# Transformer decoder layer: self-attention, cross-attention, top-two routed experts, normalisation

A Trainium2 kernel in raw Bass, and a series of changes to it. Each change is traced through the code, then its result is given.

The kernel runs five instruction streams over fixed SBUF offsets, where later phases reuse the bytes of earlier ones, and semaphores order the streams against each other. Queries and keys are split into BF16 parts and stacked in `qst` and `kst`, with rows that subtract each row's maximum, so PE produces scores ready for ACT's exponential. Cross-attention repeats this per batch with `k2st`, while SP loads the expert weights `wexp` over the stacks that are finished. DVE then routes each token to two experts, and Pool writes token numbers and weights into `metas`. In the expert phase SP loads 39 tiles of `metas`, Pool gathers rows of `x2d`, PE, ACT and DVE run the two products, and Pool adds the results into `acc`, which is normalised at the end.

## The inputs

The reference program's inputs, by name, type and shape:

~~~text
x: float32 [4, 512, 256]
ctx_1024: float32 [4, 64, 256]
L0_attn_w_q: float32 [256, 256]
L0_attn_w_k: float32 [256, 256]
L0_attn_w_v: float32 [256, 256]
L0_attn_w_o: float32 [256, 256]
L0_xattn_wq: float32 [256, 256]
L0_xattn_bq: float32 [256]
L0_xattn_wk: float32 [256, 256]
L0_xattn_bk: float32 [256]
L0_xattn_wv: float32 [256, 256]
L0_xattn_bv: float32 [256]
L0_xattn_wo: float32 [256, 256]
L0_xattn_bo: float32 [256]
L0_ffn_router_w: float32 [8, 256]
L0_ffn_w1: float32 [8, 1024, 256]
L0_ffn_w2: float32 [8, 256, 1024]
~~~

## The kernel

This version passes the check below. Parts that the changes do not touch are left out, as marked.

~~~python
from contextlib import ExitStack
import concourse.bass as bass
from concourse import mybir
F32 = mybir.dt.float32
BF16 = mybir.dt.bfloat16
I32 = mybir.dt.int32
U32 = mybir.dt.uint32
ALU = mybir.AluOpType
ACT = mybir.ActivationFunctionType
AX = mybir.AxisListType
P = 128
NB, S, D = 4, 512, 256
H, HD = 16, 16
SC = 64
T = NB * S
NT = T // P
QT = S // P
KD = D // P
NE, FF = 8, 1024
KF = FF // P
HG = 4
NU = H // HG
VW = 32
SCALE = HD ** -0.5
EPS = 1e-5
Q_PART = (0, 0, 1, 1, 0, 2)
K_PART = (0, 1, 0, 1, 2, 0)
ROWS = HD * len(Q_PART)
MROWS = ROWS + 3
M3W = 96
CAP = T // P
NSLOT = (2 * T) // P + NE - 1
PAD_BLOCK = NE * CAP
NO_TOKEN = 2 * T
def decoder_layer(nc, x, xT, ctxT, wqT, wkT, wvT, woT, xwq, xbq, xwk, xbk, xwv, xbv, xwo, xbo,
                  rwT, w1T, w2T, out, dbg=None):
    ctx = ExitStack()
    KB = 1024
    BASE = 16512
    R_CONST = BASE
    R_Q = R_CONST + 11 * KB + 768
    R_K = R_Q + 64 * KB
    R_V = R_K + 64 * KB
    R_O = R_V + 16 * KB
    R_P = R_O + 32 * KB
    R_END = R_P + 20 * KB
    assert R_END <= nc.sbuf_usable_end, (R_END, nc.sbuf_usable_end)
    place = {}
    def sb(name, cols, dt, region, rows=P):
        width = cols * (2 if dt == BF16 else 4)
        at = place.get(region, region)
        place[region] = at + (width + 31) // 32 * 32
        return nc.alloc_sbuf_tensor_at(name, [rows, cols], dt, offset=at)
    def sem(name):
        return ctx.enter_context(nc.semaphore(name))
    def ds(start, n):
        return slice(start, start + n) if isinstance(start, int) else bass.ds(start, n)
    identf = sb("identf", P, F32, R_CONST)
    identb = sb("identb", P, BF16, R_CONST)
    onesrc = sb("onesrc", 512, BF16, R_CONST, 3)
    one = sb("one", 1, F32, R_CONST)
    halves = sb("halves", NT, F32, R_CONST)
    ltri = sb("ltri", P, BF16, R_CONST)
# ... lines 64 to 81 left out
    pick = [sb(f"pick{k}", QT * NE, F32, R_CONST) for k in range(2)]
    cum = sb("cum", (QT + 1) * NE, F32, R_CONST)
    cumb = sb("cumb", QT * NE, BF16, R_CONST)
    pos = sb("pos", QT * NE, F32, R_CONST)
    slotf = [sb(f"slotf{k}", QT, F32, R_CONST) for k in range(2)]
    slot = [sb(f"slot{k}", QT, U32, R_CONST) for k in range(2)]
    cnt = sb("cnt", NE, F32, R_CONST, 1)
    ntile = sb("ntile", NE, F32, R_CONST, 1)
    spare = sb("spare", NE, F32, R_CONST, 1)
    ends = sb("ends", NE, F32, R_CONST, 1)
    wide = sb("wide", NSLOT * NE, F32, R_CONST, 1)
    wide2 = sb("wide2", NSLOT * NE, F32, R_CONST, 1)
    planf = [sb(f"planf{i}", NSLOT, F32, R_CONST, 1) for i in range(3)]
    plan = [sb(f"plan{i}", NSLOT, I32, R_CONST, 1) for i in range(2)]
    nmx = [sb(f"nmx{i}", HG * QT, F32, R_CONST) for i in range(2)]
    mres = [sb(f"mres{i}", HG * QT, F32, R_CONST) for i in range(2)]
    m3 = [sb(f"m3_{i}", M3W, BF16, R_CONST) for i in range(2)]
    mT = [sb(f"mT{i}", P, BF16, R_CONST, 3 * HG * QT) for i in range(2)]
    assert place[R_CONST] <= R_Q
    qst = sb("qst", NB * H * S, BF16, R_Q, MROWS)
    kst = sb("kst", NB * H * S, BF16, R_K, MROWS)
    vall = sb("vall", NT * D, F32, R_V)
    parts = [sb(f"parts{i}", KD * 3 * S, BF16, R_O) for i in range(2)]
    tmp = [sb(f"tmp{i}", KD * S, F32, R_O) for i in range(2)]
    wq_s = sb("wq_s", KD * D, F32, R_P)
    wk_s = sb("wk_s", KD * D, F32, R_P)
    wv_s = sb("wv_s", KD * D, F32, R_P)
    xTb = [sb(f"xTb{b}", KD * S, F32, (R_O, R_P)[b % 2]) for b in range(NB)]
    place[R_O] = R_O
    place[R_P] = R_P
    oT = sb("oT", NB * NU * S, F32, R_O)
    probs = [sb(f"probs{i}", S, F32, R_P) for i in range(8)]
    vu = [sb(f"vu{i}", QT * HG * VW, F32, R_P) for i in range(2)]
    wn = D * KD
    place[R_V] = R_V
    xr = sb("xr", NT * D, F32, R_V)
    place[R_P] = R_P
    wo_s = sb("wo_s", wn, F32, R_P)
    xwk_s = sb("xwk_s", wn, F32, R_P)
# ... lines 121 to 130 left out
    X_REG = R_K
    place[X_REG] = X_REG
    k2st = sb("k2st", H * NB * SC, BF16, X_REG, MROWS)
    v2all = sb("v2all", NB * D, F32, X_REG, SC)
# ... lines 135 to 143 left out
    mT2 = sb("mT2", 2 * P, BF16, X_REG, 3 * 8 * QT)
    assert place[X_REG] <= R_K + 48 * KB
    Y_REG = R_K + 48 * KB
    osb = [sb(f"osb{i}", D, F32, Y_REG) for i in range(2)]
# ... lines 148 to 154 left out
    rstd = sb("rstd", QT, F32, Y_REG)
    assert place[Y_REG] <= R_K + 64 * KB
    EW = KD * FF + KF * D
    place[R_Q] = R_Q
    wexp = sb("wexp", NE * EW, F32, R_Q)
    place[R_O] = R_O
    hid = sb("hid", FF, F32, R_O)
    hidT = sb("hidT", FF, F32, R_O)
    xt = [sb(f"xt{i}", D, F32, R_O) for i in range(2)]
    xtT = sb("xtT", D, F32, R_O)
    yw = [sb(f"yw{i}", D, F32, R_O) for i in range(2)]
    mt = [sb(f"mt{i}", 2, F32, R_O) for i in range(4)]
    fst = [sb(f"fst{i}", 6, F32, R_O) for i in range(NT)]
# ... lines 168 to 170 left out
    ps = ctx.enter_context(nc.psum_tensor("ps", [P, 8, 512], F32))
    scr = [nc.dram_tensor(f"scr{n}", [NB, D, 3, S], BF16).ap() for n in "qk"]
    scr2 = nc.dram_tensor("scr_q2", [NB, D, 3, S], BF16).ap()
    scrk2 = nc.dram_tensor("scr_k2", [D, 3, NB * SC], BF16).ap()
    x2d = nc.dram_tensor("x2d", [T, D], F32).ap()
    acc = nc.dram_tensor("acc", [T, D], F32).ap()
    metas = nc.dram_tensor("metas", [(PAD_BLOCK + 1) * P, 2], F32).ap()
# ... lines 178 to 186 left out
    s_v2 = sem("v2_ready")
    s_v2u = sem("v2_batch_ready")
    s_bq4 = sem("bq_scaled")
    s_fill = sem("constants_step")
    s_tp1 = [sem(f"o_turned_{n}") for n in range(2)]
    s_rec = [sem(f"sum_inverse_{n}") for n in range(2)]
# ... lines 193 to 207 left out
    s_q2st = sem("q2_parts_stored")
    s_q2l = sem("q2_stack_loaded")
    s_m2r = sem("max2_scores_ready")
    s_m2f = sem("max2_scores_used")
# ... lines 212 to 220 left out
    s_xb = sem("bias_added")
    s_x2 = [sem("x2_stored"), sem("acc_stored")]
    s_lg = sem("logits_ready")
    s_lgc = sem("logits_copied")
# ... lines 225 to 233 left out
    s_planned = sem("plan_ready")
    s_we = sem("expert_weights_loaded")
    s_mt = [sem(f"meta_loaded_{n}") for n in range(4)]
    s_g = [sem(f"x_gathered_{n}") for n in range(2)]
    s_tpx = sem("tile_x_turned")
    s_xtT = sem("tile_x_copied")
# ... lines 240 to 254 left out
    s_ident = sem("ident_ready")
    s_const = sem("const_ready")
    s_proj = sem("proj_ready")
    s_p1 = sem("part1_ready")
# ... lines 259 to 266 left out
    s_mfree = sem("max_scores_used")
    s_msplit = sem("max_split_step")
    s_m3 = sem("max_parts_ready")
    s_mrow = [sem("max_rows_even_loaded"), sem("max_rows_odd_loaded")]
# ... lines 271 to 275 left out
    def bank(n, k=1):
        return ps[:, n:n + k, :].rearrange("p a b -> p (a b)")
    FILLED = 16
    RT = 30
    SEL_STEP = 20
    POS_STEP = 26
    block = ctx.enter_context(nc.Block())
    def max_tile(w, k):
        return k if isinstance(w, int) and w == 0 else 9 * w - 1 + k + k // 4
    def max_turned(w, last=False):
        return 9 * w + (8 if last else 12)
    def tile_slot(j, k, first=False):
        return 2 * (k % 2 if first else (j + 1 + k + k // 4) % 2)
    def proj_bank(b, which):
        return 4 + 2 * ((3 * b + which) % 2)
    @block.sync
    def _(sp):
        for w_s, w in ((wq_s, wqT), (wk_s, wkT), (wv_s, wvT)):
            sp.dma_start(w_s[:, :].rearrange("p (k n) -> p k n", k=KD), w.rearrange("(k p) n -> p k n", p=P)).then_inc(s_w, 16)
        for b in range(NB):
            sp.dma_start(xTb[b][:, :].rearrange("p (k n) -> p k n", k=KD),
                         xT.rearrange("(k p) n -> p k n", p=P)[:, :, b * S:(b + 1) * S]).then_inc(s_xT[b], 16)
        sp.wait_ge(s_const, 1)
        sp.dma_start(kst[ROWS:MROWS, :].rearrange("p (a b) -> p a b", b=512),
                     onesrc[:, :].unsqueeze(1).to_broadcast([3, NB * H * S // 512, 512])).then_inc(s_ones, 16)
        sp.wait_ge(s_pad, 1)
        sp.dma_start(metas.rearrange("(p a) c -> p (a c)", p=P), pad_meta[:, :]).then_inc(s_padded, 16)
        def make_stacks(b):
# ... lines 304 to 308 left out
            for qk, stack, part in ((0, qst, Q_PART), (1, kst, K_PART)):
                sp.wait_ge(s_st[qk], 16 * (b + 1))
                for g, r in enumerate(part):
                    sp.dma_start(stack[HD * g:HD * g + HD, ds(b * H * S, H * S)].rearrange("d (h t) -> d h t", h=H),
                                 scr[qk][ds(b, 1), :, r].rearrange("b (h d) t -> d (b h) t", d=HD)).then_inc(s_stack, 16)
        def max_rows(w, j, last=False):
            sp.wait_ge(s_mfree, max_turned(w, last) + 1)
            for r in range(3):
                sp.dma_start(qst[ROWS + r:ROWS + r + 1, ds(w * HG * S, HG * S)].rearrange("p (a t) -> p a t", t=P),
                             mT[j % 2][HG * QT * r:HG * QT * (r + 1), :]).then_inc(s_mrow[j % 2], 16)
# ... lines 319 to 321 left out
        make_stacks(NB - 1)
        with sp.Fori(0, NB - 1) as b:
            for j in range(NU):
                max_rows(NU * b + j + 1, j + 1)
# ... lines 326 to 344 left out
                         scrk2[:, r].rearrange("(h d) t -> d h t", d=HD)).then_inc(s_k2, 16)
        for b in range(NB):
            sp.wait_ge(s_q2c[3], b + 1)
            sp.dma_start(scr2[ds(b, 1)].rearrange("b (m p) r t -> p (b m) (r t)", p=P),
                         parts2[:, :].rearrange("p (m a) -> p m a", m=KD)).then_inc(s_q2st, 16)
            sp.wait_ge(s_q2st, 16 * (b + 1))
            sp.wait_ge(s_q2l, 96 * b)
            for g, r in enumerate(Q_PART):
                sp.dma_start(qst[HD * g:HD * g + HD, ds(b * H * S, H * S)].rearrange("d (h t) -> d h t", h=H),
                             scr2[ds(b, 1), :, r].rearrange("b (h d) t -> d (b h) t", d=HD)).then_inc(s_q2l, 16)
        def max2_rows(b):
            sp.wait_ge(s_m2c, b + 1)
            for hh in range(2):
                for r in range(3):
                    sp.dma_start(qst[ROWS + r:ROWS + r + 1, ds(b * H * S + hh * H * S // 2, H * S // 2)]
                                 .rearrange("p (a t) -> p a t", t=P),
                                 mT2[8 * QT * r:8 * QT * (r + 1), hh * P:(hh + 1) * P]).then_inc(s_m2l, 16)
        def load_expert(e):
            if e > 0:
                sp.wait_ge(s_we, 32 * e)
            sp.dma_start(wexp[:, ds(e * EW, KD * FF)].rearrange("p (k f) -> p k f", k=KD),
                         w1T[ds(e, 1)].rearrange("e (k p) f -> p (e k) f", p=P)).then_inc(s_we, 16)
            sp.dma_start(wexp[:, ds(e * EW + KD * FF, KF * D)].rearrange("p (k n) -> p k n", k=KF),
                         w2T[ds(e, 1)].rearrange("e (k p) n -> p (e k) n", p=P)).then_inc(s_we, 16)
        max2_rows(0)
        for b in range(NB - 1):
            max2_rows(b + 1)
            sp.wait_ge(s_pv2, QT * (b + 1))
            load_expert(b)
        sp.wait_ge(s_pv2, QT * NB)
        for e in range(NB - 1, NE - 1):
            load_expert(e)
        sp.wait_ge(s_pos, NB)
        sp.wait_ge(s_x2[0], 16 * NB)
        sp.wait_ge(s_x2[1], 16 * NB)
        load_expert(NE - 1)
        sp.wait_ge(s_planned, 1)
        sp.wait_ge(s_disp, 16 * 2 * NT)
        def load_meta(t, j):
            row = sp.value_load(plan[1][0:1, ds(t, 1)], min_val=0, max_val=PAD_BLOCK * P)
            sp.dma_start(mt[j][:, :], metas[ds(row, P), :]).then_inc(s_mt[j], 16)
        for t in range(4):
            load_meta(t, t)
        with sp.Fori(0, NSLOT // 4 - 1) as i:
            for j in range(4):
                sp.wait_ge(s_sc, 16 * (4 * i + j + 1))
                load_meta(4 * i + j + 4, j)
        for t in range(NSLOT // 4 * 4, NSLOT):
            sp.wait_ge(s_sc, 16 * (t - 3))
            load_meta(t, t % 4)
        sp.wait_ge(s_sc, 16 * NSLOT)
        acc_v, out_v = (a.rearrange("(n p) d -> p n d", p=P) for a in (acc, out))
        xr_v = xr[:, :].rearrange("p (n d) -> p n d", d=D)
        for b in range(NB):
            sp.dma_start(xr_v[:, QT * b:QT * (b + 1), :], acc_v[:, QT * b:QT * (b + 1), :]).then_inc(s_fin[b], 16)
        for b in range(NB):
            sp.wait_ge(s_fn, QT * (b + 1))
            sp.dma_start(out_v[:, QT * b:QT * (b + 1), :], xr_v[:, QT * b:QT * (b + 1), :]).then_inc(s_out, 16)
        sp.wait_ge(s_out, 16 * NB)
    @block.gpsimd
    def _(pool):
        pool.memset(identf[:, :], 0.0).then_inc(s_ident, 1)
        pool.memset(onesrc[:, :], 1.0).then_inc(s_const, 1)
        pool.memset(one[:, :], 1.0).then_inc(s_const, 1)
        pool.wait_ge(s_ident, 1)
        pool.wait_ge(s_const, 2)
        pool.affine_select(out=identf[:, :], in_=identf[:, :], compare_op=ALU.not_equal, fill=1.0, base=0,
                           pattern=[[-1, P]], channel_multiplier=1).then_inc(s_ident, 1)
        pool.wait_ge(s_ident, 2)
        pool.tensor_copy(identb[:, :], identf[:, :]).then_inc(s_ident, 1)
        for i in range(2):
            pool.memset(m3[i][:, :], 0.0).then_inc(s_m3, 1)
        def copy(to, of):
            v = one[0:of.shape[0], :]
            for _ in of.shape[2:]:
                v = v.unsqueeze(1)
            return pool.tensor_tensor(to, of, v.to_broadcast(list(of.shape)), ALU.mult)
        pad_v = pad_meta[:, :].rearrange("p (a c) -> p a c", c=2)
        pool.memset(pad_v[:, :, 1], 0.0)
        pool.memset(pad_v[:, :, 0].bitcast(I32), NO_TOKEN).then_inc(s_pad, 1)
        def split_rest(b):
            for qk in range(2):
                t_v = tmp[qk][:, :].rearrange("p (m t) -> p m t", m=KD)
                p_v = parts[qk][:, :].rearrange("p (m r t) -> p m r t", m=KD, r=3)
                pool.wait_ge(s_r1, 2 * b + qk + 1)
                copy(p_v[:, :, 1, :], t_v).then_inc(s_p2, 1)
                pool.wait_ge(s_p2, 2 * b + qk + 1)
                pool.tensor_tensor(p_v[:, :, 2, :], t_v, p_v[:, :, 1, :], ALU.subtract).then_inc(s_p3, 1)
        for par in range(2):
            pool.memset(vu[par][:, :], 1.0).then_inc(s_vu, 1)
        def v_unit(u, b, j):
            pool.wait_ge(s_vu, u + 2)
            if isinstance(u, int) and u < 2:
                pass
            else:
                pool.wait_ge(s_pv, 4 * u - 4)
            copy(
                vu[j % 2][:, :].rearrange("p (t h c) -> p t h c", t=QT, h=HG)[:, :, :, 0:HD],
                vall[:, ds(b * QT * D, QT * D)].rearrange("p (t n) -> p t n", t=QT)[:, :, HG * HD * j:HG * HD * (j + 1)]
                .rearrange("p t (h d) -> p t h d", h=HG)).then_inc(s_vu, 1)
        def max_parts(w, j):
            pool.wait_ge(s_mfree, max_tile(w, 7) + 1)
            mx, rs, out3 = nmx[j % 2], mres[j % 2], m3[j % 2][:, 0:3 * HG * QT].rearrange("p (r a) -> p r a", r=3)
            if not (isinstance(w, int) and w < 2):
                pool.wait_ge(s_mready, max_turned(w - 2) + 1)
            copy(out3[:, 0, :], mx[:, :]).then_inc(s_msplit, 1)
            pool.wait_ge(s_msplit, 3 * w + 1)
            pool.tensor_tensor(rs[:, :], mx[:, :], out3[:, 0, :], ALU.subtract).then_inc(s_msplit, 1)
            pool.wait_ge(s_msplit, 3 * w + 2)
            copy(out3[:, 1, :], rs[:, :]).then_inc(s_msplit, 1)
            pool.wait_ge(s_msplit, 3 * w + 3)
            pool.tensor_tensor(out3[:, 2, :], rs[:, :], out3[:, 1, :], ALU.subtract).then_inc(s_m3, 1)
        with pool.Fori(0, NB - 1) as b:
            split_rest(b)
        max_parts(0, 0)
        split_rest(NB - 1)
        pool.wait_ge(s_vev, NB)
        v_unit(0, 0, 0)
        max_parts(1, 1)
        v_unit(1, 0, 1)
        for j in range(2, NU):
            max_parts(j, j)
            v_unit(j, 0, j)
        with pool.Fori(1, NB) as b:
            for j in range(NU):
                max_parts(NU * b + j, j)
                v_unit(NU * b + j, b, j)
        filled = [0]
        def fill(ins):
            filled[0] += 1
            ins.then_inc(s_fill, 1)
        fill(pool.memset(halves[:, :], -0.5))
        fill(pool.memset(onesb[:, :], 1.0))
        fill(pool.memset(cum[:, 0:NE], 0.0))
        for m in (ltri, lower, upper, upto):
            fill(pool.memset(m[:, :], 1.0))
        pool.wait_ge(s_fill, filled[0])
        for m, op, pattern, cm in ((ltri, ALU.is_gt, [[1, P]], -1), (lower, ALU.is_gt, [[1, NE], [-1, NE]], 0),
                                   (upper, ALU.is_ge, [[-1, NE], [1, NE]], 0), (upto, ALU.is_ge, [[1, NE], [-1, NE]], 0)):
            v = m[:, :] if len(pattern) == 1 else m[:, :].rearrange("p (e j) -> p e j", j=NE)
            fill(pool.affine_select(out=v, in_=v, compare_op=op, fill=0.0, base=0, pattern=pattern, channel_multiplier=cm))
        for m, step, n in ((first_row, T, NE), (steps, P, CAP), (numbers, 1, NSLOT)):
            fill(pool.iota(m[:, :], [[step, n]], base=0, channel_multiplier=0, allow_small_or_imprecise_dtypes=True))
        for k in range(2):
            fill(pool.iota(meta[k][:, :].bitcast(I32).rearrange("p (n c) -> p n c", c=2)[:, :, 0], [[P, NT]],
                           base=0, channel_multiplier=1))
        assert filled[0] == FILLED
        def rstd_of(ph, b):
            pool.wait_ge(s_mv[ph], QT * (b + 1))
            pool.tensor_scalar(ve[:, :], mv[:, :].rearrange("p (t c) -> p t c", c=2)[:, :, 1], EPS, None, ALU.add).then_inc(s_ve[ph], 1)
            pool.wait_ge(s_ve[ph], b + 1)
            pool.tensor_tensor(rstd[:, :], ve[:, :], halves[:, 0:QT], ALU.pow).then_inc(s_rstd[ph], 1)
        def split_q2(b):
            pool.wait_ge(s_q2c[2], b + 1)
            p_v = parts2[:, :].rearrange("p (m r t) -> p m r t", m=KD, r=3)
            pool.tensor_tensor(p_v[:, :, 2, :], q2t[:, :].rearrange("p (m t) -> p m t", m=KD), p_v[:, :, 1, :],
                               ALU.subtract).then_inc(s_q2c[3], 1)
        pool.wait_ge(s_pv, NB * NU * QT)
        pool.wait_ge(s_fill, FILLED)
        for i in range(8):
            pool.memset(probs2[i][SC:P, :], 0.0).then_inc(s_v2u, 1)
        pool.memset(v2u[SC:P, :], 0.0).then_inc(s_v2u, 1)
        pool.wait_ge(s_v2u, 9)
        pool.memset(v2u[0:SC, :], 1.0).then_inc(s_v2u, 1)
        pool.wait_ge(s_v2u, 10)
        rstd_of(0, 0)
        pool.wait_ge(s_k2c[3], 1)
        k_v = k2parts[:, :].rearrange("p (m r t) -> p m r t", m=KD, r=3)
        pool.tensor_tensor(k_v[:, :, 2, :], k2t[:, :].rearrange("p (m t) -> p m t", m=KD), k_v[:, :, 1, :],
                           ALU.subtract).then_inc(s_k2c[4], 1)
        for b in range(1, NB):
            rstd_of(0, b)
            split_q2(b - 1)
        split_q2(NB - 1)
        def max2_parts(b):
            pool.wait_ge(s_m2f, QT * (b + 1))
            pool.wait_ge(s_m2t, b)
            def v(t):
                return t[:, :].rearrange("p (g a) -> p g a", g=2)
            out3 = m32[:, :].rearrange("p (g r a) -> p g r a", g=2, r=3)
            copy(out3[:, :, 0, :], v(nmx2)).then_inc(s_m2s, 1)
            pool.wait_ge(s_m2s, 3 * b + 1)
            pool.tensor_tensor(v(mres2), v(nmx2), out3[:, :, 0, :], ALU.subtract).then_inc(s_m2s, 1)
            pool.wait_ge(s_m2s, 3 * b + 2)
            copy(out3[:, :, 1, :], v(mres2)).then_inc(s_m2s, 1)
            pool.wait_ge(s_m2s, 3 * b + 3)
            pool.tensor_tensor(out3[:, :, 2, :], v(mres2), out3[:, :, 1, :], ALU.subtract).then_inc(s_m2p, 1)
        def v2_batch(b):
            pool.wait_ge(s_pv2, QT * b)
            copy(v2u[0:SC, :].rearrange("p (h c) -> p h c", c=VW)[:, :, 0:HD],
                             v2all[:, ds(b * D, D)].rearrange("p (h d) -> p h d", d=HD)).then_inc(s_v2u, 1)
        def add_bias(b):
            v = xr[:, ds(b * QT * D, QT * D)].rearrange("p (t n) -> p t n", t=QT)
            pool.tensor_tensor(v, v, bo_s[:, :].unsqueeze(1).to_broadcast([P, QT, D]), ALU.add).then_inc(s_xb, 1)
        pool.wait_ge(s_v2, 1)
        pool.wait_ge(s_v2u, 10)
        pool.wait_ge(s_late, 16 * 11)
        pool.wait_ge(s_tp3[0], 2 * NB)
        max2_parts(0)
        v2_batch(0)
        add_bias(0)
        with pool.Fori(1, NB) as b:
            max2_parts(b)
            v2_batch(b)
            add_bias(b)
        pool.wait_ge(s_padded, 16)
        for b in range(NB + 1):
            if b < NB:
                rstd_of(1, b)
            if b == 0:
                continue
            b -= 1
            pool.wait_ge(s_slot, b + 1)
            for t in range(QT):
                for k in range(2):
                    pool.indirect_dma_start(metas, bass.IndirectOffsetOnAxis(slot[k][:, t:t + 1], 0),
                                            meta[k][:, ds(2 * (QT * b + t), 2)], None).then_inc(s_disp, 16)
        nothing, last_row = pool.alloc_register("nothing"), pool.alloc_register("last_row")
        pool.reg_mov(nothing, 0)
        def checked():
            pool.reg_add(last_row, nothing, T - 1)
            return dict(bounds_check=last_row, oob_is_err=False)
        def gather(t, j, turn):
            pool.wait_ge(s_mt[j % 4], 16 * (turn + 1))
            if not (isinstance(t, int) and t < 2):
                pool.wait_ge(s_tpx, t - 1)
            pool.indirect_dma_start(xt[j % 2][:, :], None, x2d,
                                    bass.IndirectOffsetOnAxis(mt[j % 4][:, 0:1].bitcast(U32), 0),
                                    **checked()).then_inc(s_g[j % 2], 16)
        def scatter(t, j):
            pool.wait_ge(s_yw, t + 1)
            pool.wait_ge(s_sc, 16 * t)
            pool.indirect_dma_start(acc, bass.IndirectOffsetOnAxis(mt[j % 4][:, 0:1].bitcast(U32), 0),
                                    yw[j % 2][:, :], None, **checked(),
                                    compute_op=ALU.add).then_inc(s_sc, 16)
        pool.wait_ge(s_on[1], NT)
        for i in range(2):
            pool.memset(xt[i][:, :], 0.0).then_inc(s_xt0, 1)
        pool.wait_ge(s_xt0, 2)
        pool.wait_ge(s_x2[0], 16 * NB)
        pool.wait_ge(s_x2[1], 16 * NB)
        for t in range(3):
            gather(t, t, 0)
        with pool.Fori(0, NSLOT // 4) as i:
            for j in range(4):
                gather(4 * i + j + 3, j + 3, i + (j + 3) // 4)
                scatter(4 * i + j, j)
        for t in range(NSLOT // 4 * 4, NSLOT):
            if t + 3 < NSLOT:
                gather(t + 3, t + 3, (t + 3) // 4)
            scatter(t, t)
        for b in range(NB):
            sl = slice(QT * b, QT * (b + 1))
            pool.wait_ge(s_fs, 2 * QT * (b + 1))
            pool.tensor_scalar(fve[:, sl], fmv[:, :].rearrange("p (t c) -> p t c", c=2)[:, sl, 1], EPS, None, ALU.add).then_inc(s_fv, 1)
            pool.wait_ge(s_fv, b + 1)
            pool.tensor_tensor(frs[:, sl], fve[:, sl], halves[:, 0:QT], ALU.pow).then_inc(s_fr, 1)
    @block.scalar
    def _(act):
# ... lines 604 to 611 left out
        def exps(u):
            for n in range(HG * QT):
                act.wait_ge(s_e, HG * QT * u + n + 1)
                if n % HG == 0 and not (isinstance(u, int) and 4 * u + n // HG < 2):
                    act.wait_ge(s_pv, 4 * u + n // HG - 1)
                act.activation(probs[n % 8][:, :], ps[:, 4 + n % 3, :], ACT.Exp).then_inc(s_exp, 1)
        act.wait_ge(s_proj, 3 * NB)
        exps(0)
        with act.Fori(1, NB * NU) as u:
            exps(u)
        def copy_o2(ph, n):
            act.wait_ge(s_tp2[ph], n + 1)
            act.activation(o2[n % 2][:, :], ps[:, 2 + n % 2, 0:D], ACT.Copy).then_inc(s_o2[ph], 1)
        def copy_xT(ph, b, pair):
            act.wait_ge(s_tp3[ph], 2 * b + pair + 1)
            act.activation(xTs[:, :].rearrange("p (k t) -> p k t", k=KD)[:, :, 2 * P * pair:2 * P * (pair + 1)],
                           ps[:, 6, :].rearrange("p (k t) -> p k t", k=KD), ACT.Copy).then_inc(s_xTs[ph], 1)
# ... lines 629 to 642 left out
        def q2_out(b, m):
            act.wait_ge(s_q2, 2 * b + m + 1)
            act.wait_ge(s_q2c[3], b)
            act.activation(q2t[:, m * S:(m + 1) * S], ps[:, 7 - m, :], ACT.Identity, bias=bq4_s[:, m:m + 1],
                           scale=SCALE).then_inc(s_q2t, 1)
        def q2_part1(b):
            act.wait_ge(s_q2t, 2 * b + 2)
            act.wait_ge(s_q2st, 16 * b)
            act.activation(q_v[:, :, 0, :], q2t_v, ACT.Copy).then_inc(s_q2c[0], 1)
        def q2_part2(b):
            act.wait_ge(s_q2c[1], b + 1)
            act.activation(q_v[:, :, 1, :], q2t_v, ACT.Copy).then_inc(s_q2c[2], 1)
        act.wait_ge(s_bq4, 1)
        for b in range(NB + 1):
# ... lines 657 to 673 left out
            if b > 0:
                q2_part2(b - 1)
        act.wait_ge(s_v2u, 10)
        def exps2(b):
            for h in range(H):
                act.wait_ge(s_e2, H * b + h + 1)
                if h % HG == 0 and not (isinstance(b, int) and h < 8):
                    act.wait_ge(s_pv2, NU * b + h // HG - 1)
                act.activation(probs2[h % 8][0:SC, :], ps[0:SC, 4 + h % 2, :], ACT.Exp).then_inc(s_exp2, 1)
        exps2(0)
        with act.Fori(1, NB) as b:
            exps2(b)
        x_v = xr[:, :].rearrange("p (n d) -> p n d", d=D)
        def store_x2(b):
            for k, dst in enumerate((x2d, acc)):
                act.dma_start(dst.rearrange("(n p) d -> p n d", p=P)[:, QT * b:QT * (b + 1), :],
                              x_v[:, QT * b:QT * (b + 1), :]).then_inc(s_x2[k], 16)
        for b in range(NB + 1):
            if b > 0:
# ... lines 693 to 706 left out
        def copy_xtT(t):
            act.wait_ge(s_tpx, t + 1)
            act.activation(xtT[:, :], ps[:, 6, 0:D], ACT.Copy).then_inc(s_xtT, 1)
        def gelu(t):
            act.wait_ge(s_mm1, t + 1)
            act.activation(hid[:, :], bank(0, 2), ACT.Gelu).then_inc(s_h, 1)
        copy_xtT(0)
        gelu(0)
        copy_xtT(1)
        with act.Fori(0, NSLOT // 4) as i:
            for j in range(4):
                gelu(4 * i + j + 1)
# ... lines 719 to 725 left out
    def _(dve):
# ... lines 727 to 735 left out
        def row_max(w, k, j):
# ... lines 737 to 741 left out
            dve.tensor_reduce(nmx[j % 2][:, 2 * k:2 * k + 2], ps[:, slot:slot + 2, :], AX.X, ALU.max,
                              negate=True).then_inc(s_mfree, 1)
        def max_T(w, b, j, last=False):
            n = max_turned(w, last)
            dve.wait_ge(s_mready, n + 1)
            dve.wait_ge(s_mrow[j % 2], 48 * (2 * b + j // 2))
            slot = 2 * (j % 2)
            dve.tensor_copy(mT[j % 2][:, :], ps[:, slot, :].bitcast(BF16)[0:3 * HG * QT, 0:P]).then_inc(s_mfree, 1)
# ... lines 750 to 766 left out
        for qk in range(2):
            dve.wait_ge(s_st[qk], 16 * NB)
        with dve.Fori(0, NB - 1) as b:
            for j in range(NU):
                unit(NU * b + j, b, j, False)
        for j in range(NU):
            unit(NU * (NB - 1) + j, NB - 1, j, True)
        def norm_o(ph, n):
            o_v = ps[:, n % 2, :].rearrange("p (h c) -> p h c", c=VW)
            dve.wait_ge(s_tp1[ph], n + 1)
            dve.reciprocal(rec[n % 2][:, :].unsqueeze(2), o_v[:, :, HD:HD + 1]).then_inc(s_rec[ph], 1)
            dve.wait_ge(s_rec[ph], n + 1)
            dve.tensor_tensor(osb[n % 2][:, :].rearrange("p (h d) -> p h d", d=HD), o_v[:, :, 0:HD],
                              rec[n % 2][:, :].unsqueeze(2).to_broadcast([P, H, HD]), ALU.mult).then_inc(s_on[ph], 1)
# ... lines 781 to 788 left out
        def normalise(ph, b):
            dve.wait_ge(s_rstd[ph], b + 1)
            for t in range(QT):
                n = QT * b + t
                dve.tensor_scalar(xr[:, n * D:(n + 1) * D], ybuf[t][:, :], mv[:, 2 * t:2 * t + 1], rstd[:, t:t + 1],
                                  ALU.subtract, ALU.mult).then_inc(s_xn[ph], 1)
# ... lines 795 to 806 left out
        dve.wait_ge(s_late, 16 * 11)
        def nothing():
            pass
        def k2_rest():
            dve.wait_ge(s_k2c[1], 1)
            k2t_v = k2t[:, :].rearrange("p (m t) -> p m t", m=KD)
            dve.tensor_tensor(k2t_v, k2t_v, k2parts[:, :].rearrange("p (m r t) -> p m r t", m=KD, r=3)[:, :, 0, :],
                              ALU.subtract).then_inc(s_k2c[2], 1)
        def v2_bias():
            dve.wait_ge(s_c, 2)
            dve.tensor_tensor(v2all[:, :].rearrange("p (b n) -> p b n", b=NB), bank(6, 2)[0:SC, :].rearrange("p (b n) -> p b n", b=NB),
                              bv_s[:, :].unsqueeze(1).to_broadcast([SC, NB, D]), ALU.add).then_inc(s_v2, 1)
        def q2_rest(b):
            dve.wait_ge(s_q2c[0], b + 1)
            q2t_v = q2t[:, :].rearrange("p (m t) -> p m t", m=KD)
            dve.tensor_tensor(q2t_v, q2t_v, parts2[:, :].rearrange("p (m r t) -> p m r t", m=KD, r=3)[:, :, 0, :],
                              ALU.subtract).then_inc(s_q2c[1], 1)
# ... lines 824 to 826 left out
        for b in range(NB + 1):
            end_of_attention(0, b, nothing if b == 0 else (lambda: q2_rest(b - 1)), nothing)
        def row_max2(b, t):
            dve.wait_ge(s_m2r, QT * b + t + 1)
            if t == 0:
                dve.wait_ge(s_m2p, b)
            dve.tensor_reduce(nmx2[:, :].rearrange("p (h t) -> p h t", t=QT)[:, :, t],
                              bank(2 * (t % 2), 2).rearrange("p (h k) -> p h k", k=SC), AX.X, ALU.max,
                              negate=True).then_inc(s_m2f, 1)
        def max2_T(b):
            dve.wait_ge(s_m2t, b + 1)
            dve.wait_ge(s_m2l, 96 * b)
            dve.tensor_copy(mT2[:, :], ps[:, 6, :].bitcast(BF16)[0:3 * 8 * QT, 0:2 * P]).then_inc(s_m2c, 1)
        def o2_out(b, g):
            dve.wait_ge(s_pv2, NU * b + g + 1)
            dve.tensor_copy(oT[:, ds((NU * b + g) * S, S)], ps[:, 7, :]).then_inc(s_oev2, 1)
        def cross_batch(b, last):
            for g in range(NU):
                if not last:
                    row_max2(b + 1, g)
                o2_out(b, g)
            if not last:
                max2_T(b + 1)
        for t in range(QT):
            row_max2(0, t)
        max2_T(0)
        with dve.Fori(0, NB - 1) as b:
            cross_batch(b, False)
        cross_batch(NB - 1, True)
        def v3(t):
            return t[:, :].rearrange("p (t e) -> p t e", e=NE)
        def v4(t):
            return t[:, :].rearrange("p (t e j) -> p t e j", e=NE, j=NE)
        def mask4(m):
            return m[:, :].rearrange("p (e j) -> p e j", j=NE).unsqueeze(1).to_broadcast([P, QT, NE, NE])
        def over_experts(t):
            return t[:, :].unsqueeze(2).to_broadcast([P, QT, NE])
        done = [0]
        def step(ins):
            done[0] += 1
            ins.then_inc(s_rt, 1)
            dve.wait_ge(s_rt, done[0])
        def router_logits(b):
            assert done[0] == RT * b
            dve.wait_ge(s_lg, b + 1)
            step(dve.tensor_copy(lg[:, :], ps[:, 7, 0:QT * NE]))
            step(dve.tensor_reduce(rmx[:, :], v3(lg), AX.X, ALU.max, negate=True))
            step(dve.tensor_tensor(v3(lg), v3(lg), over_experts(rmx), ALU.add))
        def route(b):
# ... lines 876 to 886 left out
            step(dve.tensor_reduce(v3(rank), v4(gt), AX.X, ALU.add))
            step(dve.tensor_scalar(top[0][:, :], rank[:, :], 0.0, None, ALU.is_equal))
            step(dve.tensor_scalar(top[1][:, :], rank[:, :], 1.0, None, ALU.is_equal))
            step(dve.tensor_scalar(sel[:, :], rank[:, :], 1.5, None, ALU.is_lt))
            for t in range(QT):
                step(dve.tensor_tensor(cum[:, (t + 1) * NE:(t + 2) * NE], cum[:, t * NE:(t + 1) * NE],
                                       sel[:, t * NE:(t + 1) * NE], ALU.add))
            step(dve.tensor_copy(cumb[:, :], cum[:, 0:QT * NE]))
            assert done[0] == RT * b + SEL_STEP
            step(dve.tensor_copy(cum[:, 0:NE], cum[:, QT * NE:(QT + 1) * NE]))
            for k in range(2):
# ... lines 898 to 900 left out
        def slots(b):
            dve.wait_ge(s_pos, b + 1)
            step(dve.tensor_tensor(v3(pos), ps[:, 7, 64:64 + QT * NE].rearrange("p (t e) -> p t e", e=NE),
                                   first_row[:, :].unsqueeze(1).to_broadcast([P, QT, NE]), ALU.add))
            assert done[0] == RT * b + POS_STEP
            dve.wait_ge(s_disp, 16 * 2 * QT * b)
            for k in range(2):
# ... lines 908 to 910 left out
            dve.tensor_copy(slot[1][:, :], slotf[1][:, :]).then_inc(s_slot, 1)
            assert done[0] == RT * (b + 1), done[0]
        dve.wait_ge(s_xb, NB)
        dve.wait_ge(s_fill, FILLED)
        for b in range(NB + 1):
            end_of_attention(1, b, nothing if b == 0 else (lambda: router_logits(b - 1)),
                             nothing if b == 0 else (lambda: route(b - 1)))
            if b > 0:
                slots(b - 1)
        planned = [0]
        def plan_step(ins):
            planned[0] += 1
            ins.then_inc(s_plan, 1)
            dve.wait_ge(s_plan, planned[0])
# ... lines 925 to 949 left out
        def copy_hT(t):
            dve.wait_ge(s_tph, t + 1)
            dve.tensor_copy(hidT[:, :], bank(2, 2)).then_inc(s_hT, 1)
        def weigh(t, j):
            dve.wait_ge(s_mm2, t + 1)
            if not (isinstance(t, int) and t < 2):
                dve.wait_ge(s_sc, 16 * (t - 1))
            dve.tensor_scalar(yw[j % 2][:, :], ps[:, 4 + j % 2, 0:D], mt[j % 4][:, 1:2], None, ALU.mult).then_inc(s_yw, 1)
        for t in range(2):
            copy_hT(t)
# ... lines 960 to 982 left out
    def _(pe):
        pe.wait_ge(s_w, 48)
        def max_half(w, h2, j):
# ... lines 986 to 994 left out
            if i == 1:
                mm.then_inc(s_mready, 1)
        def max_turn(w, j, last=False):
            pe.wait_ge(s_m3, w + 3)
            pe.wait_ge(s_mfree, max_turned(w, last) - 1)
            slot = 2 * (j % 2)
            pe.transpose(ps[:, slot, :].bitcast(BF16)[0:M3W, 0:P], m3[j % 2][:, :],
                         identb[:, :]).then_inc(s_mready, 1)
# ... lines 1003 to 1038 left out
        def exp_tile(u, n):
            kt, h = n // HG, n % HG
            if n >= 3:
                pe.wait_ge(s_exp, HG * QT * u + n - 2)
            pe.matmul(ps[:, 4 + n % 3, :], kst[:, ds((u * HG + h) * S + kt * P, P)],
                      qst[:, ds((u * HG + h) * S, S)], start=True, stop=True).then_inc(s_e, 1)
# ... lines 1045 to 1054 left out
        HALVES = (3, 4, 4, 1, 4)
# ... lines 1056 to 1106 left out
        def turn_back(ph, n):
            pe.wait_ge(s_on[ph], n + 1)
            if n >= 2:
                pe.wait_ge(s_o2[ph], n - 1)
            for k in range(KD):
                mm = pe.transpose(ps[:, 2 + n % 2, k * P:(k + 1) * P], osb[n % 2][:, k * P:(k + 1) * P], identf[:, :])
            mm.then_inc(s_tp2[ph], 1)
# ... lines 1114 to 1141 left out
        def q2_proj(b, m):
            pe.wait_ge(s_xTs[0], 2 * b + 2)
            pe.wait_ge(s_q2t, 2 * b)
            for k in range(KD):
                mm = pe.matmul(ps[:, 7 - m, :], xwq_s[:, k * D + m * P:k * D + (m + 1) * P],
                               xTs[:, k * S:(k + 1) * S], start=(k == 0), stop=(k == KD - 1))
            mm.then_inc(s_q2, 1)
        pe.wait_ge(s_v2, 1)
        def turn_x_q(b, pair):
            if pair == 0:
                pe.wait_ge(s_q2t, 2 * b)
            turn_x(0, b, pair)
# ... lines 1154 to 1165 left out
        def max2_turn(b):
            pe.wait_ge(s_m2p, b + 1)
            pe.wait_ge(s_m2c, b)
            for g in range(2):
                mm = pe.transpose(ps[:, 6, :].bitcast(BF16)[0:3 * 8 * QT, g * P:(g + 1) * P],
                                  m32[:, g * 3 * 8 * QT:(g + 1) * 3 * 8 * QT], identb[:, :])
            mm.then_inc(s_m2t, 1)
        def exp2_tile(b, h):
            if h >= 2:
                pe.wait_ge(s_exp2, H * b + h - 1)
            pe.matmul(ps[0:SC, 4 + h % 2, :], k2st[0:MROWS, ds((h * NB + b) * SC, SC)],
                      qst[0:MROWS, ds((b * H + h) * S, S)], start=True, stop=True).then_inc(s_e2, 1)
        def pv2(b, g):
            pe.wait_ge(s_exp2, H * b + HG * (g + 1))
            pe.wait_ge(s_oev2, NU * b + g)
            for h in range(HG * g, HG * (g + 1)):
                mm = pe.matmul(ps[VW * (h % HG):VW * (h % HG + 1), 7, :], v2u[:, h * VW:(h + 1) * VW],
                               probs2[h % 8][:, :], start=True, stop=True)
            mm.then_inc(s_pv2, 1)
        def cross_batch(b, last):
            pe.wait_ge(s_m2l, 96 * (b + 1))
            for g in range(NU):
                for h in range(HG * g, HG * (g + 1)):
# ... lines 1189 to 1191 left out
                    if h % HG == 2 and g > 0:
                        if g == 1:
                            pe.wait_ge(s_v2u, 11 + b)
                        pv2(b, g - 1)
            pv2(b, NU - 1)
# ... lines 1197 to 1199 left out
        pe.wait_ge(s_q2t, 2 * NB)
        pe.wait_ge(s_q2l, 96 * NB)
        for t in range(QT):
            max2_tile(0, t)
# ... lines 1204 to 1217 left out
        def positions(b):
            pe.wait_ge(s_rt, RT * b + SEL_STEP)
            pe.matmul(ps[:, 7, 64:64 + QT * NE], ltri[:, :], sel[:, :], start=True, stop=False)
            pe.matmul(ps[:, 7, 64:64 + QT * NE], onesb[:, :], cumb[:, :], start=False, stop=True).then_inc(s_pos, 1)
        pe.wait_ge(s_fill, FILLED)
        pe.wait_ge(s_oev2, NB * NU)
        for b in range(NB + 1):
# ... lines 1225 to 1232 left out
        def expert_of(t):
            return pe.value_load(plan[0][0:1, ds(t, 1)], min_val=0, max_val=NE - 1)
        def turn_tile(t, j, turn):
            pe.wait_ge(s_g[j % 2], 16 * (turn + 1))
            if not (isinstance(t, int) and t == 0):
                pe.wait_ge(s_xtT, t)
            for k in range(KD):
                mm = pe.transpose(ps[:, 6, k * P:(k + 1) * P], xt[j % 2][:, k * P:(k + 1) * P], identf[:, :])
            mm.then_inc(s_tpx, 1)
        def hidden(t):
            e = expert_of(t)
            pe.wait_ge(s_we, 32 * (e + 1))
            pe.wait_ge(s_xtT, t + 1)
            for n in range(2):
# ... lines 1247 to 1250 left out
        def turn_hidden(t):
            pe.wait_ge(s_h, t + 1)
            if not (isinstance(t, int) and t == 0):
                pe.wait_ge(s_hT, t)
            for f in range(KF):
                mm = pe.transpose(ps[:, 2 + f // 4, f % 4 * P:(f % 4 + 1) * P], hid[:, f * P:(f + 1) * P], identf[:, :])
            mm.then_inc(s_tph, 1)
# ... lines 1258 to 1286 left out
def kernel(x, ctx_1024, L0_attn_w_q, L0_attn_w_k, L0_attn_w_v, L0_attn_w_o, L0_xattn_wq, L0_xattn_bq, L0_xattn_wk,
# ... lines 1288 to 1304 left out
    args = {n[3:]: nc.dram_tensor(n, a.shape, mybir.dt.from_np(a.dtype), kind="ExternalInput").ap()
            for n, a in arrays.items()}
    args["out"] = nc.dram_tensor("out_rows", [T, D], F32, kind="ExternalOutput").ap()
# ... lines 1308 to 1311 left out
~~~

## The check

Each version is built for the chip and then run in the instruction-level simulator with its race detector on. The run must end, and the outputs must be finite and agree with the reference within bounds. A version can fail by a data race (a PSUM bank conflict among them), a semaphore race, a deadlock, NaN or inf, wrong values, a read of memory that it has not written, or a refusal by the build. The simulator fills memory that was never written with NaN and refuses most reads of bytes that still belong to an earlier tile.

## Change 1, to the kernel above

~~~diff
--- before.py
+++ after.py
@@ -581,8 +581,6 @@
         for i in range(2):
             pool.memset(xt[i][:, :], 0.0).then_inc(s_xt0, 1)
         pool.wait_ge(s_xt0, 2)
-        pool.wait_ge(s_x2[0], 16 * NB)
-        pool.wait_ge(s_x2[1], 16 * NB)
         for t in range(3):
             gather(t, t, 0)
         with pool.Fori(0, NSLOT // 4) as i:
~~~

The change removes Pool's two waits on s_x2, for the stores of x2d and acc, that stood before the first gather. Two things are to be checked: whether every gather from x2d is ordered after the stores counted by s_x2[0] through the semaphores that remain, and whether every accumulating scatter into acc is ordered after the stores counted by s_x2[1].

ACT's `store_x2` sends each batch to `x2d` and to `acc`, and each DMA adds 16 to its own semaphore, so four batches make 64 on each. SP executes `sp.wait_ge(s_x2[0], 16 * NB)` and `sp.wait_ge(s_x2[1], 16 * NB)` before `load_expert(NE - 1)`, and every `load_meta` comes after that. The Trainium skill's page "DMA: Bandwidth & Descriptors" states that such waits are taken on the issuing sequencer before dispatch, and that the full count means the data has landed.

Each gather opens with `pool.wait_ge(s_mt[j % 4], 16 * (turn + 1))`, which asks for at least 16, and `load_meta` raises that semaphore on completion. Store, SP wait, meta load and Pool wait form one chain, so the `x2d` stores precede the first gather.

The scatters stand behind gathers in Pool's stream: three before the loop, then `gather(4 * i + j + 3` ahead of `scatter(4 * i + j, j)`. Pool has passed an `s_mt` wait by then, and SP's wait on `s_x2[1]` lies before that load. The `acc` stores therefore precede every add.

Verdict: it passes the check.

Result: the version passed the check.

## Change 2, on top of change 1

~~~diff
--- before.py
+++ after.py
@@ -360,19 +360,19 @@
                                  .rearrange("p (a t) -> p a t", t=P),
                                  mT2[8 * QT * r:8 * QT * (r + 1), hh * P:(hh + 1) * P]).then_inc(s_m2l, 16)
         def load_expert(e):
-            if e > 0:
-                sp.wait_ge(s_we, 32 * e)
+            sp.wait_ge(s_we, 32 * e)
             sp.dma_start(wexp[:, ds(e * EW, KD * FF)].rearrange("p (k f) -> p k f", k=KD),
                          w1T[ds(e, 1)].rearrange("e (k p) f -> p (e k) f", p=P)).then_inc(s_we, 16)
             sp.dma_start(wexp[:, ds(e * EW + KD * FF, KF * D)].rearrange("p (k n) -> p k n", k=KF),
                          w2T[ds(e, 1)].rearrange("e (k p) n -> p (e k) n", p=P)).then_inc(s_we, 16)
         max2_rows(0)
-        for b in range(NB - 1):
+        with sp.Fori(0, NB - 1) as b:
             max2_rows(b + 1)
             sp.wait_ge(s_pv2, QT * (b + 1))
+            sp.wait_ge(s_q2l, 96 * NB)
             load_expert(b)
         sp.wait_ge(s_pv2, QT * NB)
-        for e in range(NB - 1, NE - 1):
+        with sp.Fori(NB - 1, NE - 1) as e:
             load_expert(e)
         sp.wait_ge(s_pos, NB)
         sp.wait_ge(s_x2[0], 16 * NB)
@@ -559,23 +559,20 @@
                 for k in range(2):
                     pool.indirect_dma_start(metas, bass.IndirectOffsetOnAxis(slot[k][:, t:t + 1], 0),
                                             meta[k][:, ds(2 * (QT * b + t), 2)], None).then_inc(s_disp, 16)
-        nothing, last_row = pool.alloc_register("nothing"), pool.alloc_register("last_row")
-        pool.reg_mov(nothing, 0)
-        def checked():
-            pool.reg_add(last_row, nothing, T - 1)
-            return dict(bounds_check=last_row, oob_is_err=False)
         def gather(t, j, turn):
             pool.wait_ge(s_mt[j % 4], 16 * (turn + 1))
             if not (isinstance(t, int) and t < 2):
                 pool.wait_ge(s_tpx, t - 1)
+            pool.wait_ge(s_x2[0], 16 * NB)
             pool.indirect_dma_start(xt[j % 2][:, :], None, x2d,
                                     bass.IndirectOffsetOnAxis(mt[j % 4][:, 0:1].bitcast(U32), 0),
-                                    **checked()).then_inc(s_g[j % 2], 16)
+                                    bounds_check=T - 1, oob_is_err=False).then_inc(s_g[j % 2], 16)
         def scatter(t, j):
             pool.wait_ge(s_yw, t + 1)
             pool.wait_ge(s_sc, 16 * t)
+            pool.wait_ge(s_x2[1], 16 * NB)
             pool.indirect_dma_start(acc, bass.IndirectOffsetOnAxis(mt[j % 4][:, 0:1].bitcast(U32), 0),
-                                    yw[j % 2][:, :], None, **checked(),
+                                    yw[j % 2][:, :], None, bounds_check=T - 1, oob_is_err=False,
                                     compute_op=ALU.add).then_inc(s_sc, 16)
         pool.wait_ge(s_on[1], NT)
         for i in range(2):
~~~

The change turns the expert-load loops into sp.Fori loops, puts s_x2 waits into gather and scatter, adds an s_q2l wait to SP's first expert-load loop, and passes T - 1 directly as bounds_check. Two things are to be checked: whether each load_expert writes wexp only after the last access to the qst or k2st bytes beneath it, and whether every indirect DMA, inside pool.Fori too, is bounded by T - 1.

`EW` is 4,096 F32 values, 16 KB, and one batch of `qst` is 8,192 BF16 values, also 16 KB, so experts 0 to 3 lie on batches 0 to 3. Expert 4 starts at `R_K`, on `k2st`. In trip b SP waits for `s_pv2` to reach 4(b + 1). The last `pv2` of batch b waits for 16(b + 1) exponentials, and each of those follows its `exp2_tile`, which reads both stacks. `sp.wait_ge(s_q2l, 96 * NB)` covers the query-part loads into `qst` of all four batches, and `pe.wait_ge(s_m2l, 96 * (b + 1))` has covered batch b's maximum rows, which are computed from that batch's earlier score tiles. `max2_rows(b + 1)` writes other columns. Experts 3 to 6 follow `s_pv2` at 16, after the last reader. At e = 0 the wait on `s_we` asks for 0.

`T - 1` is the Python integer 2047. The three gathers before the loop, four gathers and four scatters in each of nine trips, and the three last scatters all carry it, with no register or loop index involved. The added `s_x2` waits ask for 64, which SP has passed before any `load_meta`.

Verdict: it passes the check.

Result: the version passed the check.

## Change 3, to the kernel above

~~~diff
--- before.py
+++ after.py
@@ -451,7 +451,7 @@
             pool.wait_ge(s_msplit, 3 * w + 1)
             pool.tensor_tensor(rs[:, :], mx[:, :], out3[:, 0, :], ALU.subtract).then_inc(s_msplit, 1)
             pool.wait_ge(s_msplit, 3 * w + 2)
-            copy(out3[:, 1, :], rs[:, :]).then_inc(s_msplit, 1)
+            pool.tensor_copy(out3[:, 1, :], rs[:, :]).then_inc(s_msplit, 1)
             pool.wait_ge(s_msplit, 3 * w + 3)
             pool.tensor_tensor(out3[:, 2, :], rs[:, :], out3[:, 1, :], ALU.subtract).then_inc(s_m3, 1)
         with pool.Fori(0, NB - 1) as b:
@@ -500,13 +500,10 @@
             pool.tensor_tensor(p_v[:, :, 2, :], q2t[:, :].rearrange("p (m t) -> p m t", m=KD), p_v[:, :, 1, :],
                                ALU.subtract).then_inc(s_q2c[3], 1)
         pool.wait_ge(s_pv, NB * NU * QT)
-        pool.wait_ge(s_fill, FILLED)
         for i in range(8):
             pool.memset(probs2[i][SC:P, :], 0.0).then_inc(s_v2u, 1)
         pool.memset(v2u[SC:P, :], 0.0).then_inc(s_v2u, 1)
-        pool.wait_ge(s_v2u, 9)
         pool.memset(v2u[0:SC, :], 1.0).then_inc(s_v2u, 1)
-        pool.wait_ge(s_v2u, 10)
         rstd_of(0, 0)
         pool.wait_ge(s_k2c[3], 1)
         k_v = k2parts[:, :].rearrange("p (m r t) -> p m r t", m=KD, r=3)
~~~

The change uses pool.tensor_copy for the second part in max_parts and removes Pool's waits on s_fill and s_v2u around the memsets of probs2 and v2u. Two things are to be checked: whether every reader of halves, probs2 and v2u is ordered after the instruction that fills it, and whether tensor_copy leaves in out3[:, 1, :] the BF16 value that the final subtraction needs.

`halves` is among the first seven fills, and `pool.wait_ge(s_fill, filled[0])` there waits for 7. ACT's `act.wait_ge(s_v2u, 10)` and PE's `pe.wait_ge(s_v2u, 11 + b)` cover the ten memsets of `probs2` and `v2u`. These readers are ordered. `pool.tensor_copy` rounds F32 `rs` to the BF16 of `m3`, as the product with `one` did, and still raises `s_msplit`.

Pool breaks against itself. Nine fills follow the wait for 7, the last an iota into `meta[1]` on 128 partitions. Then comes `pool.memset(probs2[i][SC:P, :], 0.0)`, from partition 64. The wait on `s_pv` counts PE's products and covers no fill. The Trainium skill's page "GPSIMD Engine Reference" states that consecutive Pool instructions are no barrier between Q7 cores.

Counted from each instruction's first partition, partitions 64 to 79 are the fifth core's share of the iota and the first core's share of the memset. The first core can start the memset while the fifth still writes, so two cores write the same 16 partitions at once: a race, although the two tiles differ. `rstd_of(0, 0)` can meet the memsets the same way, but later in the stream.

Verdict: it fails with a data race.

Result: the version failed with a data race.

~~~text
RaceCondition: Serialization hazard (Pool instruction with Q7 core 4 writing SBUF partitions 64-79 then Pool instruction with Q7 core 0 writing SBUF partitions 64-79): the earlier instruction is Pool instruction #131 and engine Pool is only synchronized with Pool instructions through #122 when the current instruction issues; two Q7 cores both reading, or both writing, the same 16 SBUF partitions at the same time can corrupt data and hang the Pool engine (seen on trn2 hardware). Make the Pool engine wait for the earlier instruction's completion before it issues the current one.
Earlier instruction:
I-1077 :  PL Iota out=[dt.int32@meta1_64_set:[[32, 128], [2, 16]]] pattern=[[128, 16]] base=0 channel_multiplier=1  update:S[constants_step]++1
Current instruction:
[cut]
~~~
